# A change to a kernel

A Trainium2 kernel in raw Bass. Each change is traced through the code before it is run; then its result is given, and at the end why.

## The inputs

From the reference program:

~~~python
kernel_name = 'mk_xattn_ffn_d1_seqx_r8_db92a5'
~~~

The reference program's inputs, by name, type and shape:

~~~text
x: float32 [8, 128, 512]
ctx_4096: float32 [8, 128, 512]
L0_xattn_Wq: float32 [512, 4096]
L0_xattn_Wk: float32 [512, 512]
L0_xattn_Wv: float32 [512, 512]
L0_xattn_Wo: float32 [4096, 512]
L0_ffn_weight: float32 [512, 512]
L0_ffn_bias: float32 [512]
L0_ffn_gate_w: float32 [8, 512]
L0_ffn_in_channel_scale: float32 [8, 512]
L0_ffn_out_channel_scale: float32 [8, 512]
~~~

## The kernel

This version passes the check below. Parts that the changes do not touch are left out, as marked.

~~~python
import concourse.bass as bass
from concourse import mybir
from contextlib import ExitStack
HI, LO = 0, 1
TERMS = ((HI, HI), (HI, LO), (LO, HI))
def xattn_ffn(nc, x, ctx, wq, wk, wv, wo, ffn_w, ffn_b, gate_w, in_cs, out_cs, out):
    fp32 = mybir.dt.float32
    f32r = mybir.dt.float32r
    ALU = mybir.AluOpType
    ACT = mybir.ActivationFunctionType
    AX = mybir.AxisListType
    P = 128
    B, T, D = x.shape
    HC = D // P
    HEADS = wq.shape[1] // P
    G = wk.shape[1] // P
    QH = 4
    QUADS = HEADS // G // QH
# ... lines 19 to 22 left out
    NHALF = B // HALF
    UNITS = NHALF * QH
    PRE_UNITS = 2 * B + 2 * G * NHALF
    SCALE = float(P) ** -0.5
    EPS = 1e-5
    OS = 4
    LEAD = 3
    NB = KEYS // 32
    QB = P // 32
    es = ExitStack()
    with es:
        def sb(stack, name, shape, dt=fp32):
            return stack.enter_context(nc.sbuf_tensor(name, shape, dt))
        def sem(name):
            return es.enter_context(nc.semaphore(name))
        k_park = nc.dram_tensor("k_park", (G, P, B, 2, KEYS), fp32).ap()
        v_park = nc.dram_tensor("v_park", (G, P, B, 2, KC, P), fp32).ap()
        p_park = nc.dram_tensor("p_park", (4, QB, P, KC * QH * 32), fp32).ap()
        r_park = nc.dram_tensor("r_park", (4, QB, QH, 32), fp32).ap()
# ... lines 42 to 46 left out
        ident = sb(es, "ident", [P, P])
# ... lines 48 to 63 left out
        with ExitStack() as pre:
# ... lines 65 to 69 left out
            v_stage = sb(pre, "v_stage", [P, 2, G, 2, KC, P], f32r)
            k_stage = sb(pre, "k_stage", [P, 2, HALF, 2, QB, KC, 32], f32r)
            gate_raw = sb(pre, "gate_raw", [P, D])
        with ExitStack() as att:
            p_turned1 = sb(att, "p_turned1", [P, NB, QH, 32])
            with ExitStack() as fin:
# ... lines 76 to 78 left out
                oscale = sb(fin, "oscale", [P, OS, D])
# ... lines 80 to 87 left out
            p_high = sb(att, "p_high", [P, QB, KC, QH * 32], f32r)
            r_all0 = sb(att, "r_all0", [P, P * QH])
            p_low = sb(att, "p_low", [P, 2, QB, KC, QH * 32], f32r)
# ... lines 91 to 103 left out
        PILED, ALONE = (0, 2, 3, 4), (1, 5, 6)
# ... lines 105 to 116 left out
        sgnT = wq_ring[:, 0:2].rearrange("p a s c n -> p (a s c n)").rearrange("p (c n) -> p c n", c=HC)
        ffn_raw = [raw_a[:, c] for c in range(2)] + [yT[:, c].rearrange("p c t -> p (c t)") for c in range(2)]
        bank = [es.enter_context(nc.psum_tensor(f"bank{i}", [P, 512], fp32)) for i in range(8)]
        s_bank, t_bank, proj_bank = bank[0:2], bank[2:4], bank[6:8]
# ... lines 121 to 125 left out
        oscale_bank = [proj_bank[0]] * B
        prod_bank = [proj_bank[1]] * (B - 3) + [wo_bank, s_bank[0]]
# ... lines 128 to 134 left out
        ffn_in = [sem(f"ffn_in{c}") for c in range(HC)]
# ... lines 136 to 143 left out
        wv_hi, wv_lo, wk_hi, wk_lo, wq_hi, wq_lo, wo_hi, wo_lo = (
            sem(n) for n in ("wv_hi", "wv_lo", "wk_hi", "wk_lo", "wq_hi", "wq_lo", "wo_hi", "wo_lo"))
# ... lines 146 to 149 left out
        proj_ready, proj_hi, proj_lo = sem("proj_ready"), sem("proj_hi"), sem("proj_lo")
        sum_ready, x_ready, z2_ready = sem("sum_ready"), sem("x_ready"), sem("z2_ready")
# ... lines 152 to 165 left out
        sgn_step, sgn_ready, sgnt_ready, sgnt_copied, gatet_ready, gatet_copied = (
            sem(n) for n in ("sgn_step", "sgn_ready", "sgnt_ready", "sgnt_copied", "gatet_ready",
# ... lines 168 to 180 left out
        c_units = [(0, 0, proj_bank[0]), (1, 0, proj_bank[1]), (2, 0, x_bank[0]), (3, 0, x_bank[1]),
                   (2, 1, x_bank[0]), (3, 1, x_bank[1]), (0, 1, proj_bank[0]), (1, 1, proj_bank[1])]
        block = es.enter_context(nc.Block())
        def count(g, per_quad, qd, k):
            return g * (QUADS * per_quad) + (per_quad * qd + k)
        def quad_after(g, qd, k):
            return (g, qd + k) if qd + k < QUADS else (g + 1, qd + k - QUADS)
        def step_after(g, qd, t, k):
            return (g, qd, t + k) if t + k < B else (*quad_after(g, qd, 1), t + k - B)
        def pairs(g, qd, t):
            return g * (QUADS * B // 2) + (B // 2 * qd + t // 2 + 1)
        def head_cols(h):
            return slice(h * P, (h + 1) * P)
        def steps(g, qd, k):
            return g * (QUADS * B) + (B * qd + k + 1)
        def number(g, qd):
            return g * QUADS + qd
        def split(q, u):
            return HC + PRODUCTS * (q - 1) + u + 1
        def summed(q, k):
            return 4 * (q - 1) + k + 1
        T2_READ = 8 * (G * QUADS - 2) + 2 * PILED.index(2) + 2
        def queries(q, k):
            return PRE_UNITS + UNITS * q + k
# ... lines 205 to 211 left out
        def _(sp):
# ... lines 213 to 216 left out
            def load_x(b):
                sp.dma_start(acc[:, b, :], x[b]).then_inc(x_in[b], 16)
            def load_c(b):
                sp.dma_start(craw[:, b, :], ctx[b]).then_inc(c_in[b], 16)
            def load_wq(g, quad, c):
                cols = bass.ds(g * (QUADS * QH * P) + quad * QH * P, QH * P)
                sp.dma_start(raw_a[:, c, :], wq_v[:, c, cols]).then_inc(wq_in, 16)
            def load_wo(g, quad, h):
                head = bass.ds(g * (QUADS * QH) + quad * QH + h, 1)
                sp.dma_start(raw_b[:, h, :], wo_v[:, head, :].rearrange("p a n -> p (a n)")
                             ).then_inc(wo_in, 16)
            def load_k(j):
                g, b = divmod(j, QUADS * B)
                sp.dma_start(words(kg[:, j % 2]), k_park[g, :, b % B]).then_inc(k_in[j % 2], 16)
            def load_v(j):
# ... lines 232 to 238 stand in the diff
                sp.dma_start(w_raw[i], wq_v[:, 2 * k:2 * k + 2, cols]).then_inc(block_in[i], 16)
            load_c(0)
            for c in range(HC):
                sp.dma_start(raw_a[:, c, :], wv[c * P:(c + 1) * P, :]).then_inc(wv_in[c], 16)
            load_c(1)
            load_x(0)
            load_x(1)
            for b in range(2, B):
                load_c(b)
                load_x(b)
                if b == 4:
                    sp.dma_start(raw_b[:, :, :], wk.rearrange("(c p) n -> p c n", p=P)
                                 ).then_inc(wk_in, 16)
            sp.dma_start(gate_raw[0:E, :], gate_w).then_inc(gate_in, 16)
            sp.dma_start(bias_b[:, :], ffn_b.rearrange("(a n) -> a n", a=1).broadcast_to((P, D))
                         ).then_inc(bias_in, 16)
            for b in range(B):
                sp.wait_ge(proj_lo, v_units.index((b, 1)) + 1)
# ... lines 257 to 270 left out
            for u in range(G * NHALF):
                g, half = divmod(u, NHALF)
                sp.wait_ge(proj_lo, 2 * B + 2 * u + 2)
# ... lines 274 to 285 left out
            sp.wait_ge(wq_lo, HC)
            for i in range(4):
                load_block(1, i)
            for i in range(2):
                sp.wait_ge(v_parked[i], 16 * (B // 2))
                sp.wait_ge(k_parked[i], 16 * (G * NHALF // 2))
            sp.wait_ge(proj_ready, PRE_UNITS)
            def park_p(g, qd, t):
                for p in range(2):
                    sp.wait_ge(turned[p], steps(g, qd, t + 1))
                sp.dma_start(p_park[t % 4].rearrange("i (r j) e -> (i r) (j e)", j=QB),
# ... lines 297 to 299 left out
                for i in range(QB):
# ... lines 301 to 308 left out
            def fetch_r(g, qd, t):
                sp.wait_ge(r_parked[t % 2], 16 * QB * pairs(g, qd, t))
# ... lines 311 to 329 left out
            def step(g, qd, t, last):
                final = last and qd == QUADS - 1
                first = g == 0 and qd == 0 and t == 0
                q = number(g, qd)
                if not first and not (final and t + 1 >= B):
                    fetch_p(*step_after(g, qd, t, 1))
                if not (final and t + LEAD - 1 >= B):
                    park_p(*step_after(g, qd, t, LEAD - 1))
                if not (final and t + LEAD + 1 >= B):
                    for p in range(2):
                        sp.wait_ge(s_ready[p], steps(*step_after(g, qd, t, LEAD - 1)) + 1)
                    load_k(B * q + t + LEAD + 1)
                if not (final and t + 2 >= B):
                    sp.wait_ge(av_ready, steps(g, qd, t + 1))
                    load_v(B * q + t + 2)
                if not (final and t + 1 >= B):
                    fetch_r(*step_after(g, qd, t, 1))
                if not final:
                    for h in {1: (0, 1), 5: (2,), 6: (3,)}.get(t, ()):
                        sp.wait_ge(wo_lo, count(g, QH, qd, QH))
                        load_wo(*quad_after(g, qd, 1), h)
                    if t in (2, 3, 4, 5) and not last and (q, t) != (0, 2):
                        sp.wait_ge(wq_lo, split(q + 1, {2: 2, 3: 3, 4: 4, 5: 6}[t]))
                        sp.wait_ge(sum_ready, summed(q + 1, 3))
# ... lines 354 to 368 stand in the diff
                        step(g, qd, t, last)
            for g in range(G):
                group(g, g == G - 1)
            for b in range(B - 1):
                sp.wait_ge(out_ready, b + 1)
                sp.dma_start(out[b], acc[:, b, :]).then_inc(out_stored, 16)
            for i in range(2):
                cols = slice(i * (D // 2), (i + 1) * (D // 2))
                sp.wait_ge(half_out, i + 1)
                sp.dma_start(out[B - 1][:, cols], acc[:, B - 1, cols]).then_inc(out_stored, 16)
            sp.wait_ge(out_stored, 16 * (B + 1))
        @block.gpsimd
        def _(pool):
            open_loop(pool, p_lo)
            pool.memset(ident[:, :], 0.0).then_inc(zeroed, 1)
            pool.memset(neg_half[:, :], -0.5).then_inc(const_ready, 1)
# ... lines 385 to 387 left out
            pool.affine_select(out=ident[:, :], in_=ident[:, :], compare_op=ALU.not_equal, fill=1.0,
# ... lines 389 to 431 left out
            for c in range(HC):
# ... lines 433 to 437 left out
                low.then_inc(wq_lo, 1)
# ... lines 439 to 460 left out
            def ffn_add(b):
                pool.wait_ge(scaled_ready, b + 1)
                pool.wait_ge(bias_added, b + 1)
                nc.gpsimd.tensor_tensor(acc[:, b], acc[:, b], oscale[:, b % OS], ALU.add
# ... lines 465 to 471 left out
            def w_sum(q, k):
                if k:
                    pool.wait_ge(sum_ready, summed(q, k - 1))
                if k == 0:
                    if q > 1:
                        pool.wait_ge(wq_lo, split(q - 1, 5))
# ... lines 478 to 482 left out
                    out, left, right, op = w_raw[R21], w_raw[R11], w_raw[R21], ALU.subtract
                elif k == 2:
                    pool.wait_ge(wq_lo, split(q, 0))
                    out, left, right, op = w_raw[R11], s1_sum, w_raw[R11], ALU.subtract
                else:
                    pool.wait_ge(wq_lo, split(q, 1))
                    out, left, right, op = w_raw[R12], w_raw[R12], w_raw[R11], ALU.subtract
                nc.gpsimd.tensor_tensor(out, left, right, op).then_inc(sum_ready, 1)
            def left_rest(q, u):
                slot = q_slot(q, u)
                pool.wait_ge(wq_hi, split(q, u))
                nc.gpsimd.tensor_tensor(slot[:, LO], q_left[u], slot[:, HI], ALU.subtract
                                        ).then_inc(wq_lo, 1)
            def wo_rest(g, qd, h):
                pool.wait_ge(wo_hi, count(g, QH, qd, h + 1))
# ... lines 498 to 504 stand in the diff
                    pool.wait_ge(sgn_ready, c)
                nc.gpsimd.tensor_scalar(yf[:, 0], ffn_raw[c], 0.0, None, ALU.is_lt
                                        ).then_inc(sgn_step, 1)
                pool.wait_ge(sgn_step, 2 * c + 1)
                nc.gpsimd.tensor_scalar(ffn_raw[c], ffn_raw[c], 0.0, None, ALU.is_gt
                                        ).then_inc(sgn_step, 1)
                pool.wait_ge(sgn_step, 2 * c + 2)
                nc.gpsimd.tensor_tensor(ffn_raw[c], ffn_raw[c], yf[:, 0], ALU.subtract
                                        ).then_inc(sgn_ready, 1)
            def step(g, qd, t, last):
                q = number(g, qd)
                if t == 0:
                    for h in range(QH):
                        wo_rest(g, qd, h)
                p_rest(*step_after(g, qd, t, 1))
# ... lines 520 to 530 left out
                if not (last and qd == QUADS - 1):
                    if t == 0 and q > 0:
                        left_rest(q + 1, 2)
                    if t == 1:
                        left_rest(q + 1, 3)
                        if q > 0:
                            w_sum(q + 1, 3)
                    if t == 2:
                        left_rest(q + 1, 4)
                    if t == 3:
                        left_rest(q + 1, 5)
                    if t == 4:
                        left_rest(q + 1, 6)
                if not last:
                    if t == 5:
                        left_rest(q + 2, 0)
                        w_sum(q + 2, 0)
                    if t == 6:
# ... lines 549 to 556 stand in the diff
                    p_rest(g, qd, t + 1)
                make_rstd(B + t - 1)
                if t >= 2:
                    bias_add(t - 2)
                if t >= 4:
                    ffn_add(t - 4)
            def group(g, last):
                for qd in range(QUADS):
                    for t in range(B):
                        if last and qd == QUADS - 1 and t > 0:
                            final_step(t)
                        else:
                            step(g, qd, t, last)
            pool.wait_ge(scales_ready, 1)
            w_sum(1, 0)
            w_sum(1, 1)
            left_rest(1, 0)
            p_rest(0, 0, 0)
            for g in range(G - 1):
# ... lines 576 to 578 left out
            group(G - 1, True)
# ... lines 580 to 588 left out
        def _(act):
            open_loop(act, *exp_ready, p_hi, o_hi)
            def copy(dst, src):
                return nc.scalar.activation(dst, src, ACT.Copy)
            def split_hi(pair, raw, c, sem_):
                copy(pair[:, HI, c, :], raw[:, c, :]).then_inc(sem_, 1)
            def xt_half(b):
                act.wait_ge(xt_ready, b + 1)
                copy(xT[:, HI, :, b * T:(b + 1) * T],
                     t_bank[0][:, :].rearrange("p (c t) -> p c t", c=HC)).then_inc(xt_hi, 1)
            def ct_half(b):
                act.wait_ge(ct_ready, b + 1)
                copy(cT[:, HI, :, b * T:(b + 1) * T],
# ... lines 602 to 607 left out
            def v_half(n):
# ... lines 609 to 612 left out
                copy(v_stage[:, b % 2, :, HI, kc, :],
                     proj_bank[n % 2][:, :].rearrange("p (g d) -> p g d", g=G)).then_inc(proj_hi, 1)
# ... lines 615 to 632 left out
            def xs_half(i):
                n = (T3, T2, T4).index(i)
                act.wait_ge(xs_step, 5 + 2 * n)
                copy(x_sum[:, i, HI], q_tmp[:, 0]).then_inc(xs_hi, 1)
            act.wait_ge(gatet_ready, 1)
            copy(gateT[:, :, :], t_bank[0][:, 0:HC * E].rearrange("p (c e) -> p c e", c=HC)
                 ).then_inc(gatet_copied, 1)
            act.wait_ge(wq_in, 16 * HC)
            for c in range(HC):
                for m in range(2):
                    high = copy(wq_block(m, c // 2)[:, HI, c % 2], raw_a[:, c, 2 * P * m:2 * P * (m + 1)])
                high.then_inc(wq_hi, 1)
            for u in range(G * NHALF):
                if 3 <= u < 6:
# ... lines 647 to 650 left out
                    copy(scales[rows], y[rows]).then_inc(scales_hi, 1)
                if u >= 2:
                    act.wait_ge(k_parked[u % 2], 16 * (u // 2))
                for kc in range(KC):
                    n = 2 * B + 2 * u + kc
                    act.wait_ge(proj_ready, n + 1)
                    copy(k_stage[:, u % 2, :, HI, :, kc, :],
                         proj_bank[n % 2][:, :].rearrange("p (b r j) -> p b j r", b=HALF, j=QB)
# ... lines 659 to 664 left out
            def q_half(u):
                half, h = divmod(u, QH)
                act.wait_ge(proj_ready, PRE_UNITS + u + 1)
                done = 0
                if u == QH - 1:
                    done = T
                    nc.scalar.activation(qT[:, HI, h, 0:T], proj_bank[u % 2][:, 0:T], ACT.Copy,
                                         scale=SCALE).then_inc(first_hi, 1)
                    act.wait_ge(first_lo, 1)
                nc.scalar.activation(qT[:, HI, h, half * 512 + done:(half + 1) * 512],
                                     proj_bank[u % 2][:, done:512], ACT.Copy, scale=SCALE
# ... lines 676 to 689 left out
            def p1_copy(q, h):
                act.wait_ge(x_ready, 8 * (q - 1) + h + 1)
# ... lines 692 to 695 left out
                copy(q_tmp[:, 0, h], x_bank[h][:, :]).then_inc(p1_copied, 1)
            def exps(g, qd, t, p, first=False):
                act.wait_ge(max_ready[p], steps(g, qd, t + 1))
                act.wait_ge(turned[p], steps(g, qd, t))
                if not first:
                    act.wait_ge(rsum_ready, steps(g, qd, t - 1))
                for j in range(2):
                    h = 2 * p + j
                    ins = nc.scalar.activation(prob[:, p, j], s_bank[p][:, j * KEYS:(j + 1) * KEYS],
                                               ACT.Exp, bias=nmax[:, p, j:j + 1],
                                               accum_out=esum[:, t % 2, h:h + 1])
                ins.then_inc(exp_ready[p], 1)
            def p_half(g, qd, t, first=False):
# ... lines 709 to 712 left out
                copy(p_high[:, :].rearrange("p i c q -> p (i c q)"),
                     p_low[:, t % 2].bitcast(fp32).rearrange("p i c q -> p (i c q)")).then_inc(p_hi, 1)
            def left_half(q, u):
# ... lines 716 to 718 left out
                else:
                    act.wait_ge(sum_ready, summed(q, {2: 2, 3: 1, 5: 0, 6: 3}[u]))
                i = PRODUCTS * (q - 1) + u
                if i >= 3:
                    pq, pu = divmod(i - 3, PRODUCTS)
                    if pu in PILED:
                        act.wait_ge(x_ready, 8 * pq + 2 * PILED.index(pu) + 2)
                    else:
                        act.wait_ge(z2_ready, 6 * pq + 2 * ALONE.index(pu) + 2)
                else:
                    act.wait_ge(proj_ready, PRE_UNITS + (6 if i < 2 else 8))
                copy(q_slot(q, u)[:, HI], q_left[u]).then_inc(wq_hi, 1)
            def wo_half(g, qd, h):
                if h == 0:
                    act.wait_ge(wo_in, 16 * count(g, QH, qd, QH))
                if h < QH - 1:
                    act.wait_ge(wo_free, count(g, QH - 1, qd, h + 1))
                else:
                    act.wait_ge(wo_ready, steps(g, qd, 0))
                split_hi(wo_pair, raw_b, h, wo_hi)
            def o_half(g, qd, t):
                act.wait_ge(o_scaled, steps(g, qd, t))
                act.wait_ge(wo_ready, steps(g, qd, t))
                copy(oT[:, HI].rearrange("p h (i q) -> p h i q", i=QB),
# ... lines 743 to 749 stand in the diff
                copy(routeT[:, :], router_bank[b][:, 0:T]).then_inc(routet_copied, 1)
            def oscale_copy(b):
                act.wait_ge(oscale_ready, b + 1)
                if b >= OS:
                    act.wait_ge(out_ready, b - OS + 1)
                act.wait_ge(gfac_ready, b + 1)
                nc.scalar.activation(oscale[:, b % OS], oscale_bank[b][:, :], ACT.Copy,
                                     scale=gfac[:, b:b + 1]).then_inc(oscale_copied, 1)
            def z_half(b):
                act.wait_ge(z_ready, b + 1)
                if b >= 2:
                    act.wait_ge(ffn_ready, b - 1)
                copy(z_pair[:, b % 2, HI], router_bank[b][:, :].rearrange("p (c t) -> p c t", c=HC)
                     ).then_inc(z_hi, 1)
            def yt_copy(b):
# ... lines 765 to 768 left out
                copy(yT[:, b % 2], router_bank[b][:, :].rearrange("p (c t) -> p c t", c=HC)
# ... lines 770 to 774 left out
            def step(g, qd, t, last):
                final, ahead = last and qd == QUADS - 1, step_after(g, qd, t, LEAD)
# ... lines 777 to 783 left out
                exps(*ahead, 0)
                p_half(*step_after(g, qd, t, 1))
                q = number(g, qd)
                if not final:
                    for k in {2: (0, 1), 6: (4,), 7: (6,)}.get(t, ()):
                        c_half(q + 1, k)
                exps(*ahead, 1)
                if q == 0 and t == 0:
                    act.wait_ge(proj_ready, PRE_UNITS + UNITS)
                    copy(x_block(0, 1)[:, HI], q_tmp[:, 1]).then_inc(t1_hi, 1)
                if not final:
# ... lines 795 to 798 left out
                if not final:
# ... lines 800 to 804 left out
                if final:
                    sgn_copy(0)
                    sgn_copy(1)
            def ffn_norm(b):
                i = B + b
                if b == 0:
                    act.wait_ge(sgn_ready, HC)
# ... lines 812 to 816 left out
            def final_step(t):
                g, qd = G - 1, QUADS - 1
# ... lines 819 to 821 left out
                early = 2 < t < B - LEAD
                if early:
                    ffn_norm(t - 1)
                if t == 2:
                    p_half(g, qd, t + 1)
                o_half(g, qd, t)
                if t == 1:
                    p_half(g, qd, t + 1)
                if t >= 2:
                    gate_exp(t - 2)
                if t == 2:
                    exps(g, qd, t + LEAD, 0)
                if t in LATE_NORM:
                    routet_copy(t - 2)
                if not early:
                    ffn_norm(t - 1)
                if t + LEAD < B and t != 2:
# ... lines 839 to 849 stand in the diff
            def group(g, last):
                for qd in range(QUADS):
                    for t in range(B):
                        if last and qd == QUADS - 1 and t > 0:
                            final_step(t)
                        else:
                            step(g, qd, t, last)
            for u in range(QH):
                q_half(u)
            for t in range(LEAD - 1):
                exps(0, 0, t, 0, first=True)
                exps(0, 0, t, 1, first=True)
                q_half(QH + t)
            exps(0, 0, LEAD - 1, 0)
            left_half(1, 0)
            left_half(1, 1)
            p_half(0, 0, 0, first=True)
            exps(0, 0, LEAD - 1, 1)
            q_half(QH + LEAD - 1)
            q_half(QH + LEAD)
            for g in range(G - 1):
                group(g, False)
            group(G - 1, True)
# ... lines 873 to 885 left out
        def _(dve):
# ... lines 887 to 918 left out
            def v_rest(n):
                b, kc = v_units[n]
                dve.wait_ge(proj_hi, n + 1)
                subtract(v_stage[:, b % 2, :, LO, kc, :],
                         proj_bank[n % 2][:, :].rearrange("p (g d) -> p g d", g=G),
                         v_stage[:, b % 2, :, HI, kc, :]).then_inc(proj_lo, 1)
# ... lines 925 to 951 left out
            for u in range(G * NHALF):
# ... lines 953 to 955 left out
                for kc in range(KC):
                    n = 2 * B + 2 * u + kc
                    dve.wait_ge(proj_hi, n + 1)
                    subtract(k_stage[:, u % 2, :, LO, :, kc, :],
                             proj_bank[n % 2][:, :].rearrange("p (b r j) -> p b j r", b=HALF, j=QB),
                             k_stage[:, u % 2, :, HI, :, kc, :]).then_inc(proj_lo, 1)
            def q_rest(u):
                half, h = divmod(u, QH)
                done = 0
                if u == QH - 1:
                    done = T
                    dve.wait_ge(first_hi, 1)
                    nc.vector.scalar_tensor_tensor(qT[:, LO, h, 0:T], proj_bank[u % 2][:, 0:T], SCALE,
                                                   qT[:, HI, h, 0:T], ALU.mult, ALU.subtract
                                                   ).then_inc(first_lo, 1)
                dve.wait_ge(proj_hi, PRE_UNITS + u + 1)
                cols = slice(half * 512 + done, (half + 1) * 512)
                nc.vector.scalar_tensor_tensor(qT[:, LO, h, cols], proj_bank[u % 2][:, done:512], SCALE,
                                               qT[:, HI, h, cols], ALU.mult, ALU.subtract
                                               ).then_inc(proj_lo, 1)
            def c_rest(q, k):
# ... lines 977 to 979 left out
                nc.vector.scalar_tensor_tensor(qT[:, LO, h, cols], src[:, :], SCALE, qT[:, HI, h, cols],
                                               ALU.mult, ALU.subtract).then_inc(proj_lo, 1)
            def c11_add(q, h):
                dve.wait_ge(z2_ready, 6 * (q - 1) + h + 1)
                dve.wait_ge(p1_copied, 2 * (q - 1) + h + 1)
                nc.vector.tensor_tensor(proj_bank[h][:, :], proj_bank[h][:, :], q_tmp[:, 0, h], ALU.add
                                        ).then_inc(c11_added, 1)
            def u2_add(q, h):
                dve.wait_ge(x_ready, 8 * (q - 1) + h + 3)
# ... lines 989 to 994 left out
            def u3_add(q, h):
                dve.wait_ge(x_ready, 8 * (q - 1) + h + 5)
# ... lines 997 to 1000 left out
            def c21_add(q, h):
                dve.wait_ge(x_ready, 8 * (q - 1) + h + 7)
# ... lines 1003 to 1005 left out
            def c22_add(q, h):
                dve.wait_ge(z2_ready, 6 * (q - 1) + h + 3)
                dve.wait_ge(proj_lo, queries(q, h + 3))
                nc.vector.tensor_tensor(x_bank[h][:, :], proj_bank[h][:, :], q_tmp[:, 0, h], ALU.add
                                        ).then_inc(c22_added, 1)
                dve.wait_ge(u3_added, 2 * (q - 1) + h + 1)
                nc.vector.tensor_tensor(q_tmp[:, 1, h], proj_bank[h][:, :], q_tmp[:, 1, h], ALU.add
                                        ).then_inc(u4_added, 1)
            def c12_add(q, h):
                dve.wait_ge(z2_ready, 6 * (q - 1) + h + 5)
                dve.wait_ge(u4_added, 2 * (q - 1) + h + 1)
                nc.vector.tensor_tensor(proj_bank[h][:, :], proj_bank[h][:, :], q_tmp[:, 1, h], ALU.add
# ... lines 1018 to 1022 left out
            def row_recip(g, qd, t, first=False):
# ... lines 1024 to 1027 left out
                if not first:
                    dve.wait_ge(r_parked[t % 2], 16 * QB * (pairs(g, qd, t) - 1))
# ... lines 1030 to 1035 left out
                elif j >= 6:
                    dve.wait_ge(p_parked[j % 2], 16 * (j // 2))
                nc.vector.transpose(
                    turned_place(j)[:, :, 2 * p:2 * p + 2, :].rearrange("p k h q -> p h k q"),
                    prob[:, p].rearrange("p h (k e) -> p h k e", e=32)).then_inc(turned[p], 1)
            def accumulate(g, qd, t):
                dve.wait_ge(wo_ready, steps(g, qd, t + 1))
                nc.vector.tensor_tensor(acc[:, t], wo_bank[:, :], acc[:, t], ALU.add
                                        ).then_inc(acc_ready, 1)
            def o_scale(g, qd, t):
                dve.wait_ge(av_ready, steps(g, qd, t + 1))
                dve.wait_ge(r_in[t % 2], 16 * pairs(g, qd, t))
                nc.vector.tensor_tensor(av_bank[:, :], av_bank[:, :], r_all[t % 2][:, :], ALU.mult
                                        ).then_inc(o_scaled, 1)
            def o_rest(g, qd, t):
                dve.wait_ge(o_hi, steps(g, qd, t + 1))
# ... lines 1052 to 1057 stand in the diff
            def z_make(b):
                dve.wait_ge(iscale_ready, b + 1)
                nc.vector.tensor_tensor(router_bank[b][:, :], router_bank[b][:, :],
                                        yT[:, b % 2].rearrange("p c t -> p (c t)"), ALU.mult
                                        ).then_inc(z_ready, 1)
            def z_rest(b):
                dve.wait_ge(z_hi, b + 1)
                subtract(z_pair[:, b % 2, LO],
                         router_bank[b][:, :].rearrange("p (c t) -> p c t", c=HC),
                         z_pair[:, b % 2, HI]).then_inc(z_lo, 1)
            def gate_max(b):
                dve.wait_ge(logit_ready, b + 1)
                nc.vector.tensor_reduce(gmin[b], router_bank[b][:, 0:E], AX.X, ALU.min
                                        ).then_inc(gmin_ready, 1)
                dve.wait_ge(gmin_ready, b + 1)
                dve.wait_ge(rstd_ready, 2 * (B + b) + 2)
# ... lines 1074 to 1077 left out
            def gate_route(b):
# ... lines 1079 to 1081 left out
                blocks = route3[:, :].bitcast(f32r).rearrange("p (r e) -> p r e", r=4)
                nc.vector.tensor_scalar(blocks[:, 0:2, 0:E],
# ... lines 1084 to 1087 left out
                subtract(blocks[:, 2, 0:E], gexp[b], blocks[:, 0, 0:E]).then_inc(route_ready, 1)
# ... lines 1089 to 1095 left out
            def ffn_scale(b):
                dve.wait_ge(ffn_ready, b + 1)
                dve.wait_ge(oscale_copied, b + 1)
                nc.vector.tensor_tensor(oscale[:, b % OS], prod_bank[b][:, :], oscale[:, b % OS], ALU.mult
                                        ).then_inc(scaled_ready, 1)
            def last_out(b, i):
# ... lines 1102 to 1105 left out
                nc.vector.tensor_tensor(product, product, oscale[:, b % OS, cols], ALU.mult
# ... lines 1107 to 1111 left out
            def step(g, qd, t, last):
                final, ahead = last and qd == QUADS - 1, step_after(g, qd, t, LEAD)
                q = number(g, qd)
                if t == 5 and not final:
# ... lines 1116 to 1121 left out
                if not final:
# ... lines 1123 to 1134 left out
                if not final:
# ... lines 1136 to 1140 left out
                        u2_add(q + 1, 1)
                        c_rest(q + 1, 0)
                    if t == 3:
                        u3_add(q + 1, 0)
                        u3_add(q + 1, 1)
                    if t == 4:
                        c21_add(q + 1, 0)
                        c21_add(q + 1, 1)
                    if t == 5:
                        c22_add(q + 1, 0)
                    if t == 6:
                        c12_add(q + 1, 0)
                    if t == 7:
                        c12_add(q + 1, 1)
                        c_rest(q + 1, 5)
                turn(*ahead, 1)
# ... lines 1157 to 1162 stand in the diff
                    accumulate(g, qd, t - 1)
                    if t >= 3:
                        z_make(t - 3)
                        ffn_stats(t - 1)
                    o_scale(g, qd, t)
                    if t > 1:
                        gate_max(t - 2)
                    if t >= 3:
                        z_rest(t - 3)
                    o_rest(g, qd, t)
                    if t == 1:
                        ffn_stats(t - 1)
                else:
                    z_make(t - 3)
                    accumulate(g, qd, t - 1)
                    o_scale(g, qd, t)
# ... lines 1179 to 1182 left out
                    gate_route(t - 2)
                if t + LEAD >= B:
                    ffn_stats(t - 1)
                if t + LEAD < B:
                    row_max(g, qd, t + LEAD, 0)
                if t == 2:
                    ffn_stats(t - 1)
                if t >= 2 and t not in LATE_NORM:
                    gate_route(t - 2)
                if t + LEAD < B:
                    row_max(g, qd, t + LEAD, 1)
                    turn(g, qd, t + LEAD, 0)
                if t >= 2:
                    gate_factor(t - 2)
                if 3 <= t < B - 1:
                    ffn_scale(t - 3)
# ... lines 1199 to 1204 stand in the diff
                        dve.wait_ge(route3_zeroed, 1)
                    for t in range(B):
                        if last and qd == QUADS - 1 and t > 0:
                            final_step(t)
                        else:
                            step(g, qd, t, last)
            dve.wait_ge(zeroed, 3)
            for u in range(QH):
                q_rest(u)
            for t in range(LEAD):
                row_max(0, 0, t, 0)
                row_max(0, 0, t, 1)
                turn(0, 0, t, 0)
                turn(0, 0, t, 1)
                row_recip(0, 0, t, first=t < 2)
                q_rest(QH + t)
            q_rest(QH + LEAD)
            for g in range(G - 1):
                group(g, False)
            group(G - 1, True)
            accumulate(G - 1, QUADS - 1, B - 1)
# ... lines 1226 to 1244 left out
        def _(pe):
# ... lines 1246 to 1255 left out
            def xt_transpose(b):
                pe.wait_ge(y_ready, b + 1)
                pe.wait_ge(xt_lo, b)
                for c in range(HC):
                    last = nc.tensor.transpose(t_bank[0][:, c * T:(c + 1) * T],
                                               y[:, b % 2, c * P:(c + 1) * P], ident[:, :])
                last.then_inc(xt_ready, 1)
            def ct_transpose(b):
                pe.wait_ge(c_in[b], 16)
                pe.wait_ge(ct_lo, b)
                for c in range(HC):
                    last = nc.tensor.transpose(t_bank[1][:, c * T:(c + 1) * T],
                                               craw[:, b, c * P:(c + 1) * P], ident[:, :])
                last.then_inc(ct_ready, 1)
            pe.wait_ge(const_ready, 2)
            def keep_running(count):
                for _ in range(count):
                    nc.tensor.matmul(wo_bank[:, :], scales[:, 0, 0:P], scales[:, 0, :], start=True, stop=True)
            def first_unit():
                n = 0
                pe.wait_ge(ct_hi, 1)
                for a, w, c in ((HI, HI, 0), (LO, HI, 0), (HI, HI, 1), (LO, HI, 1), (HI, LO, 0), (HI, HI, 2),
# ... lines 1278 to 1285 left out
                    last = nc.tensor.matmul(proj_bank[0][:, :], cT[:, a, c, 0:T], wv_pair[:, w, c, :],
# ... lines 1287 to 1289 left out
            def v_unit(n, turned_between=None):
# ... lines 1291 to 1294 left out
                if n >= 2:
                    pe.wait_ge(proj_lo, n - 1)
                done = 0
                for a, w in ((HI, HI), (LO, HI), (HI, LO)):
# ... lines 1299 to 1302 left out
                    for c in range(HC):
                        last = nc.tensor.matmul(proj_bank[n % 2][:, :], src[:, a, c, b * T:(b + 1) * T],
# ... lines 1305 to 1325 left out
            for c in range(HC):
                last = nc.tensor.matmul(t_bank[0][:, c * E:(c + 1) * E],
                                        gate_raw[0:E, c * P:(c + 1) * P], ident[0:E, 0:E],
# ... lines 1329 to 1331 left out
            for u in range(G * NHALF):
                g, half = divmod(u, NHALF)
                for kc, src in enumerate((cT, xT)):
                    n = 2 * B + 2 * u + kc
                    pe.wait_ge(proj_lo, n - 1)
                    product(proj_bank[n % 2][:, :],
# ... lines 1338 to 1340 left out
            def q_unit(u):
                half, h = divmod(u, QH)
                pe.wait_ge(wq_lo, QH)
                pe.wait_ge(proj_lo, PRE_UNITS + u - 1)
                product(proj_bank[u % 2][:, :],
# ... lines 1346 to 1348 left out
            def q_product(q, u, heads):
                piled = u in PILED
                left, right = q_slot(q, u), q_right[u]
                for h in heads:
                    done = 2 * (q - 1) + h + 1
                    pe.wait_ge(wq_lo, split(q, u))
                    if u == 0:
                        if q > 1:
                            pe.wait_ge(proj_lo, queries(q - 1, h + 5))
                    elif u == 1:
                        pe.wait_ge(proj_lo, queries(q - 1, h + 7))
# ... lines 1360 to 1366 left out
                    elif u == 5:
                        pe.wait_ge(proj_lo, queries(q, h + 1))
# ... lines 1369 to 1373 left out
                    for a, b in ((HI, HI), (LO, HI), (HI, LO)):
                        for c in range(2):
                            last = nc.tensor.matmul((x_bank if piled else proj_bank)[h][:, :],
# ... lines 1377 to 1379 left out
                    last.then_inc(x_ready if piled else z2_ready, 1)
            def scores(g, qd, t, p):
                if g == 0 and qd == 0 and t == 0 and p == 1:
                    pe.wait_ge(proj_lo, PRE_UNITS + QH - 1)
                    pe.wait_ge(first_lo, 1)
                elif t % HALF == 0:
                    q = number(g, qd)
                    if q > 0 and t == HALF:
                        pe.wait_ge(proj_lo, queries(q, (UNITS, UNITS - 2)[p]))
                    else:
                        pe.wait_ge(proj_lo, queries(q, QH * (t // HALF) + 2 * p + 2))
# ... lines 1391 to 1414 left out
            def project_first(g, qd, t, heads):
                pe.wait_ge(acc_ready, steps(g, qd, t))
                pe.wait_ge(o_hi, steps(g, qd, t + 1))
                for h in heads:
                    for w in (HI, LO):
                        if t == 0 and w == LO:
                            pe.wait_ge(wo_lo, count(g, QH, qd, h + 1))
                        elif t == 0:
                            pe.wait_ge(wo_hi, count(g, QH, qd, h + 1))
# ... lines 1424 to 1429 left out
                    if t == B - 1:
                        last.then_inc(wo_free, 1)
            def project_out(g, qd, t, heads):
                if heads[0] == 0:
                    pe.wait_ge(acc_ready, steps(g, qd, t))
                    pe.wait_ge(o_hi, steps(g, qd, t + 1))
                    pe.wait_ge(o_lo, steps(g, qd, t + 1))
                for h in heads:
                    if t == 0:
                        pe.wait_ge(wo_lo, count(g, QH, qd, h + 1))
                    for s, w in TERMS:
                        last = nc.tensor.matmul(
                            wo_bank[:, :], oT[:, s, h, :], wo_pair[:, w, h, :],
                            start=((s, w) == TERMS[0] and h == 0),
                            stop=((s, w) == TERMS[-1] and h == QH - 1))
                    if t == B - 1 and h < QH - 1:
# ... lines 1446 to 1461 stand in the diff
                    pe.wait_ge(exp_ready[1], steps(G - 1, QUADS - 1, B))
                elif b >= 2:
                    pe.wait_ge(z_lo, b - 1)
                for c in range(HC):
                    last = nc.tensor.transpose(router_bank[b][:, c * T:(c + 1) * T],
                                               yf[:, b % 2, c * P:(c + 1) * P], ident[:, :])
                last.then_inc(yt_ready, 1)
            def logits(b):
                pe.wait_ge(yt_copied, b + 1)
                for c in range(HC):
                    last = nc.tensor.matmul(router_bank[b][:, 0:E], yT[:, b % 2, c, :],
                                            gateT[:, c, :], start=(c == 0), stop=(c == HC - 1))
                last.then_inc(logit_ready, 1)
            def route_transpose(b):
                pe.wait_ge(route_ready, b + 1)
                nc.tensor.transpose(router_bank[b][:, 0:T], route3[:, :], ident[:, :]
                                    ).then_inc(routet_ready, 1)
            def channel_scales(b):
# ... lines 1480 to 1485 left out
                if b == 0:
                    pe.wait_ge(sgnt_copied, HC)
# ... lines 1488 to 1491 left out
            def ffn_product(b, parts=(HI, LO)):
                for s in parts:
                    if s == LO:
                        pe.wait_ge(z_lo, b + 1)
                    else:
                        if b == 0:
                            pe.wait_ge(sgnt_copied, HC)
                        elif b < B - 3:
                            pe.wait_ge(scaled_ready, b)
                        elif b == B - 3:
                            pe.wait_ge(acc_ready, steps(G - 1, QUADS - 1, B))
                        else:
                            pe.wait_ge(exp_ready[0], steps(G - 1, QUADS - 1, B))
                        pe.wait_ge(z_hi, b + 1)
                    for c in range(HC):
                        last = nc.tensor.matmul(prod_bank[b][:, :], z_pair[:, b % 2, s, c, :],
                                                sgnT[:, c, :], start=(s == HI and c == 0),
# ... lines 1509 to 1511 left out
            def last_product(b):
                half = D // 2
                pe.wait_ge(z_lo, B - 2)
                for s in (HI, LO):
                    pe.wait_ge((z_hi, z_lo)[s], b + 1)
                    for i in range(2):
                        for c in range(HC):
                            last = nc.tensor.matmul(last_prod[i][:, 0:half], z_pair[:, b % 2, s, c, :],
                                                    sgnT[:, c, i * half:(i + 1) * half],
                                                    start=(s == HI and c == 0),
                                                    stop=(s == LO and c == HC - 1))
                        if s == LO:
                            last.then_inc(half_ready, 1)
            def step(g, qd, t, last):
                final, ahead = last and qd == QUADS - 1, step_after(g, qd, t, LEAD)
                attend(g, qd, t)
                scores(*ahead, 0)
                if not final:
                    q = number(g, qd) + 1
                    if t < PRODUCTS - 1:
                        q_product(q, t, (0, 1))
                    else:
                        q_product(q, PRODUCTS - 1, (t - (PRODUCTS - 1),))
                scores(*ahead, 1)
                if final:
                    project_first(g, qd, t, (0, 1))
# ... lines 1538 to 1546 stand in the diff
                if t + LEAD >= B:
                    ffn_product(t - 3, (HI,))
                if t >= 2:
                    logits(t - 2)
# ... lines 1551 to 1559 stand in the diff
                if t >= 2:
                    route_transpose(t - 2)
                if t not in LATE_ROWS:
                    y_transpose(t - 1)
                project_out(g, qd, t, (2, 3))
                if t == 2:
                    channel_scales(t - 2)
                if t in LATE_ROWS:
                    y_transpose(t - 1)
                if t > 2:
                    channel_scales(t - 2)
            def group(g, last):
                for qd in range(QUADS):
                    for t in range(B):
                        if last and qd == QUADS - 1 and t > 0:
                            final_step(t)
# ... lines 1576 to 1579 left out
            for t in range(LEAD):
# ... lines 1581 to 1583 left out
            q_unit(QH + LEAD)
            pe.wait_ge(gatet_copied, 1)
            for g in range(G - 1):
                group(g, False)
            pe.wait_ge(scales_ready, 1)
            group(G - 1, True)
# ... lines 1590 to 1620 left out
~~~

## The check

Each version is built for the chip and then run in the instruction-level simulator with its race detector on. The run must end, and the outputs must be finite and agree with the reference within bounds. A version can fail by a data race, a semaphore race, a deadlock, NaN or inf, wrong values, a read of memory that it has not written, or a refusal by the build. The simulator fills memory that was never written with NaN and refuses most reads of bytes that still belong to an earlier tile.

## Change 1, to the kernel above

~~~diff
--- before.py
+++ after.py
@@ -232,7 +232,10 @@
                 g, b = divmod(j, QUADS * B)
                 sp.dma_start(words(vg[:, j % 2]), v_park[g, :, b % B]).then_inc(v_in[j % 2], 16)
             def load_ffn(c):
-                sp.dma_start(ffn_raw[c], ffn_w[c * P:(c + 1) * P, :]).then_inc(ffn_in[c], 16)
+                blocks = ffn_w.rearrange("(j s) (c i r) -> c i s j r", s=32, c=HC, r=32)[c]
+                for i in range(QB):
+                    sp.dma_start(ffn_raw[c][32 * i:32 * i + 32].rearrange("s (j r) -> s j r", r=32), blocks[i]
+                                 ).then_inc(ffn_in[c], 16)
             def load_block(q, i):
                 m, k = BLOCKS[i]
                 cols = slice(q * (QH * P) + 2 * P * m, q * (QH * P) + 2 * P * (m + 1))
@@ -354,15 +357,13 @@
                         if (q, t) == (0, 3):
                             load_block(q + 2, R11)
                         load_block(q + 2, (R11, R21, R22, R12)[t - 2])
-                    if last and t == 2:
-                        sp.wait_ge(wq_lo, split(q + 1, 3))
-                        sp.wait_ge(sum_ready, summed(q + 1, 3))
-                        load_ffn(0)
-                        load_ffn(1)
-                    if last and t == 3:
-                        sp.wait_ge(x_ready, T2_READ)
-                        load_ffn(2)
-                        load_ffn(3)
+                    if last and 2 <= t < 2 + HC:
+                        if t == 2:
+                            sp.wait_ge(wq_lo, split(q + 1, 3))
+                            sp.wait_ge(sum_ready, summed(q + 1, 3))
+                        if t == 4:
+                            sp.wait_ge(x_ready, T2_READ)
+                        load_ffn(t - 2)
             def group(g, last):
                 for qd in range(QUADS):
                     for t in range(B):
@@ -498,7 +499,7 @@
                 nc.gpsimd.tensor_tensor(wo_pair[:, LO, h, :], raw_b[:, h, :], wo_pair[:, HI, h, :],
                                         ALU.subtract).then_inc(wo_lo, 1)
             def sgn(c):
-                pool.wait_ge(ffn_in[c], 16)
+                pool.wait_ge(ffn_in[c], 16 * QB)
                 if c == 0:
                     pool.wait_ge(x_ready, T2_READ)
                 else:
@@ -549,8 +550,8 @@
                         w_sum(q + 2, 1)
                         w_sum(q + 2, 2)
                         left_rest(q + 2, 1)
-                if last and qd == QUADS - 2 and 3 <= t < 3 + HC:
-                    sgn(t - 3)
+                if last and qd == QUADS - 2 and 4 <= t < 4 + HC:
+                    sgn(t - 4)
             def final_step(t):
                 g, qd = G - 1, QUADS - 1
                 if t + 1 < B:
@@ -743,7 +744,7 @@
                      av_bank[:, :].rearrange("p (i h q) -> p h i q", i=QB, h=QH)).then_inc(o_hi, 1)
             def sgn_copy(c):
                 act.wait_ge(sgnt_ready, c + 1)
-                copy(sgnT[:, c, :], proj_bank[c % 2][:, :]).then_inc(sgnt_copied, 1)
+                copy(sgnT[:, c, :], oscale[:, c]).then_inc(sgnt_copied, 1)
             def routet_copy(b):
                 act.wait_ge(routet_ready, b + 1)
                 act.wait_ge(oscale_ready, b)
@@ -839,11 +840,11 @@
                     exps(g, qd, t + LEAD, 0)
                 if 2 < t < B - 1:
                     p_half(g, qd, t + 1)
+                if t + LEAD < B:
+                    exps(g, qd, t + LEAD, 1)
                 if t == 1:
                     sgn_copy(2)
                     sgn_copy(3)
-                if t + LEAD < B:
-                    exps(g, qd, t + LEAD, 1)
                 if t >= 2 and t not in LATE_NORM:
                     routet_copy(t - 2)
                 yt_copy(t - 1)
@@ -1052,6 +1053,11 @@
                 subtract(oT[:, LO].rearrange("p h (i q) -> p h i q", i=QB),
                          av_bank[:, :].rearrange("p (i h q) -> p h i q", i=QB, h=QH),
                          oT[:, HI].rearrange("p h (i q) -> p h i q", i=QB)).then_inc(o_lo, 1)
+            def sgn_turn(c):
+                dve.wait_ge(sgn_ready, c + 1)
+                dve.wait_ge(x_ready, 8 * (G * QUADS - 1))
+                dve.wait_ge(z2_ready, 6 * (G * QUADS - 1))
+                nc.vector.transpose(oscale[:, c], ffn_raw[c]).then_inc(sgnt_ready, 1)
             def ffn_stats(b):
                 dve.wait_ge(acc_ready, steps(G - 1, QUADS - 1, b + 1))
                 layer_stats(B + b, b)
@@ -1157,6 +1163,9 @@
                 row_recip(*ahead)
                 if not final:
                     accumulate(g, qd, t)
+                else:
+                    sgn_turn(0)
+                    sgn_turn(1)
             def final_step(t):
                 g, qd = G - 1, QUADS - 1
                 if t + LEAD < B:
@@ -1199,6 +1208,9 @@
                 if t + LEAD < B:
                     turn(g, qd, t + LEAD, 1)
                     row_recip(g, qd, t + LEAD)
+                if t == 1:
+                    sgn_turn(2)
+                    sgn_turn(3)
             def group(g, last):
                 for qd in range(QUADS):
                     if last and qd == QUADS - 1:
@@ -1446,16 +1458,6 @@
                         last.then_inc(wo_free, 1)
                 if heads[-1] == QH - 1:
                     last.then_inc(wo_ready, 1)
-            def sgn_transpose(c):
-                pe.wait_ge(sgn_ready, HC)
-                if c >= 2:
-                    pe.wait_ge(sgnt_copied, c - 1)
-                else:
-                    pe.wait_ge(proj_lo, count(G - 1, UNITS, QUADS - 1, PRE_UNITS + UNITS))
-                for r in range(HC):
-                    last = nc.tensor.transpose(proj_bank[c % 2][:, r * P:(r + 1) * P],
-                                               ffn_raw[r][:, c * P:(c + 1) * P], ident[:, :])
-                last.then_inc(sgnt_ready, 1)
             def y_transpose(b):
                 pe.wait_ge(y_ready, B + b + 1)
                 if b == B - 1:
@@ -1538,9 +1540,6 @@
                     project_out(g, qd, t, (2, 3))
                 else:
                     project_out(g, qd, t, (0, 1, 2, 3))
-                if final:
-                    sgn_transpose(0)
-                    sgn_transpose(1)
             def final_step(t):
                 g, qd = G - 1, QUADS - 1
                 attend(g, qd, t)
@@ -1551,9 +1550,6 @@
                 if t + LEAD < B:
                     scores(g, qd, t + LEAD, 0)
                     scores(g, qd, t + LEAD, 1)
-                if t == 1:
-                    sgn_transpose(2)
-                    sgn_transpose(3)
                 if LEAD <= t < B - 1:
                     ffn_product(t - 3, (HI, LO) if t + LEAD < B else (LO,))
                 project_first(g, qd, t, (0, 1))
~~~

### Trace

1. The hunks, in order.
   - `load_ffn`: one row-block DMA becomes QB=4 DMAs into 32-partition bands of `ffn_raw[c]`; each adds 16 to `ffn_in[c]`.
   - SP step: `load_ffn(0..3)` move to t=2,3,4,5, with the `T2_READ` wait at t=4.
   - `sgn`: waits for `16 * QB`.
   - Pool step: `sgn(c)` moves from t=3..6 to t=4..7.
   - `sgn_copy`: source `proj_bank[c % 2]` becomes `oscale[:, c]`.
   - ACT `final_step`: `exps(..., 1)` now precedes `sgn_copy(2)`, `sgn_copy(3)`.
   - DVE: new `sgn_turn(c)`, a transpose from `ffn_raw[c]` into `oscale[:, c]`, incrementing `sgnt_ready`; called for 0,1 at the end of final t=0 and 2,3 at the end of final t=1.
   - PE: `sgn_transpose` and its four calls go, with its waits on `sgn_ready`, `sgnt_copied` and `proj_lo`.

2. Sizes. Each query unit writes 512 columns per half and a chunk of `yT` is a 512-word row, so D=512, HC=4, T=128, HALF=4. `final_step` and the t=7 branches give B=8. Group steps guarded by `last` call `load_ffn` in every non-final quad, and `sgn` runs at `QUADS - 2`; these match at QUADS=2.

3. Is the loaded layout right? Take W=`ffn_w`. The rearrange has j of 16, s=32, c=4, i=4, r=32. So `ffn_raw[c][32i+s, 32j+r] = W[32j+s, 128c+32i+r]`. The Trainium skill's VectorE page says the DVE transpose works on independent 32×32 blocks. Block (i,j) becomes `oscale[32i+r, c, 32j+s] = W[32j+s, 128c+32i+r]`, that is `[p, n] = W[n, 128c+p]`. The removed code gave column `rP+q`, partition p from `ffn_raw[r][q, cP+p] = W[rP+q, 128c+p]`. They agree; for example c=1, p=37, n=70 gives W[70,165] on both routes (i=1, r=5, j=2, s=6). The sign operation is elementwise, so it commutes with the new layout.

4. Legality. The DMA destination is 32 partitions × 16 × 32 and the source has the same shape, with partition as dim 0. The destination bands are disjoint. `ffn_raw` previously fed a PE transpose against fp32 `ident` into an fp32 bank, and `oscale` is fp32, so the DVE transpose has one 4-byte dtype. Its 128 and 512 are multiples of 32. The ACT copy writes `sgnT` from SBUF instead of PSUM, which is allowed.

5. Can `ffn_in[c]` be met early? Four DMAs share it, and partial increments mix. The only printed wait is `16 * QB` = 64, the full total, so every byte has landed. No intermediate value is waited for.

6. SP timing. For the last group's first quad, q+1 = GQ-1 where GQ = G*QUADS. At t=2 the same two waits stand before `load_ffn(0)`. `load_ffn(1)` follows at t=3 on the same queue, later than before. `T2_READ = 8*(GQ-2)+4` is product 2 of quad GQ-1, both heads. It stands at t=4 before `load_ffn(2)`, and `load_ffn(3)` follows. PE issues that product at its t=2. No load became earlier than in the printed passing order.

7. Pool timing. `sgn(3)` runs at t=7, and its load is at SP t=5. SP step 5 waits for scores of step 8 (PE step 5), `av_ready` of step 5 and the parking of r; none need Pool t=7. The scratch `yf[:, 0]` is protected from ACT by `act.wait_ge(sgn_ready, HC)` in `ffn_norm(0)`. No cycle.

8. `sgn_turn(0)` waits `sgn_ready` 1, `x_ready` 8*(GQ-1) and `z2_ready` 6*(GQ-1). Products run for quads 1..GQ-1, with 4 piled × 2 and 3 alone × 2, so those are exactly the totals, reached by PE at t=7 of the previous quad. The waits are reachable, and they prove PE has finished reading `wq_ring`. That replaces the ordering PE's own queue gave `sgnT`, which lies on `wq_ring[:, 0:2]`: ACT writes `sgnT` only after `sgnt_ready`.

9. Deadlock at final t=1? DVE must pass `turn(g, qd, 4, 1)` before `sgn_turn(2)`. That turn needs the probabilities of step 4, p=1, from ACT `exps(g, qd, 4, 1)`. ACT issues it before `sgn_copy(2)` in the new order; in the old order this would have been a cycle. `exps` needs `rsum_ready` for step 3, which DVE's `row_recip(*ahead)` gives at t=0 before `sgn_turn(0)`. DVE's `o_rest(1)` needs `o_half(1)`, earlier on ACT. `ffn_stats(0)` on DVE precedes these and feeds ACT's `ffn_norm(0)`. PE issues `scores(4)` without any sgn wait. No cycle appears.

10. At final t=0, DVE reaches `sgn_turn(0)` after `turn(*ahead, 1)` and `row_recip`; ACT has issued `exps(*ahead, 1)` before `sgn_copy(0)`. This closes too.

11. Does anything overwrite `ffn_raw[2]` or `[3]`, which are `yT[:, 0]` and `yT[:, 1]`, while DVE still reads? `yt_copy(0)` is on ACT at t=1 after `sgn_copy(2)` and `sgn_copy(3)`. Those wait `sgnt_ready` 3 and 4, so both DVE reads have completed. `yt_copy(1)` comes at t=2. Closed by `act.wait_ge(sgnt_ready, c + 1)`.

12. The removed PE wait on `proj_lo`: who now orders PE's next writes of `proj_bank` after DVE's `c_rest` reads? At final t=1, `scores(g, qd, 4, 0)` meets `t == HALF` with q>0 and waits `queries(q, UNITS)`, all units. `channel_scales(0)` comes at t=2 and also waits `sgnt_copied` HC. `ffn_product(0)` is later and waits the same. `y_transpose(0)` at t=1 also follows those scores. The banks stay ordered.

13. `oscale` reuse. `oscale_copy(0)` writes slot 0 after `oscale_ready`, which comes from PE after `sgnt_copied` reached 4. All four ACT reads have then ended, and DVE's writes before them. Slots 1..3 follow. `ffn_scale(0)` waits `oscale_copied`. Closed.

14. What lies under `oscale` before final t=0? It is in `fin`, whose space is reused by later `att` tensors, in part in omitted lines 80-87 and 91-103. Passing code first wrote slot 0 around t=2 and slot 3 around t=5; now all four are written at t=0 and 1. `p_high`, `p_low` and `r_all0` remain live past t=5, so the passing code could not have them under `oscale`. Projection temporaries are the plausible neighbours: `x_sum` is read by PE and covered by the new `x_ready`/`z2_ready` waits, and `q_tmp` is last read by DVE in `c12_add`. A tensor dying between t=1 and t=5 cannot be excluded, as the deciding lines are left out.

15. DVE neighbours: `sgn_turn` consumes nothing from the preceding DVE instruction and has one input, so neither a stale same-engine read nor the two-quadrant hang arises. No SBUF is added.

16. Weighing. Layout, counts, queue order and bank reuse all close. The riskiest new access is the early write of `oscale[:, c]`; the printed waits on `x_ready` and `z2_ready` close it for products' operands, with the overlay itself unseen. Next is `ffn_raw[2]` against `yt_copy(0)`, closed by `sgnt_ready`. The forecast is a pass, with a residual chance of a race in the overlay.

Verdict before the run: it passes the check (chance of passing: 77 in 100).

### Result

The version passed the check. It also gave the right result on a Trainium2 chip.

## Why change 1 passed

A near version deadlocked:

~~~text
DeadlockException: Deadlock detected!
simulate(): machine quiescent with 35 timeline(s) still parked — deadlock:
  core 0 I-10280: parked on SemWait { wait: SyncWait { sync_type: semaphore, id: 223, ant_name: Some("yt_copied"), wait_mode: sem_ge_imm, wait_value: Some(1), wait_reg: None }, receive_overhead_ns: 29 }
  core 0 I-1418: parked on SemWait { wait: SyncWait { sync_type: semaphore, id: 196, ant_name: Some("turned1"), wait_mode: sem_ge_imm, wait_value: Some(62), wait_reg: None }, receive_overhead_ns: 0 }
[cut]
~~~

From that version to this one:

~~~diff
--- before.py
+++ after.py
@@ -841,9 +841,9 @@
                 if 2 < t < B - 1:
                     p_half(g, qd, t + 1)
+                if t + LEAD < B:
+                    exps(g, qd, t + LEAD, 1)
                 if t == 1:
                     sgn_copy(2)
                     sgn_copy(3)
-                if t + LEAD < B:
-                    exps(g, qd, t + LEAD, 1)
                 if t >= 2 and t not in LATE_NORM:
                     routet_copy(t - 2)
~~~

The weakest place is final t=1, where ACT and DVE each need the other. `sgn_copy(2)` waits for `sgnt_ready` 3, given by `sgn_turn(2)`. DVE issues that after `turn(g, qd, t + LEAD, 1)`, which reads the `prob` written by `exps(g, qd, t + LEAD, 1)` on ACT. Here `exps(..., 1)` stands before `sgn_copy(2)`, so the turn, then `sgn_turn(2)` and `sgn_turn(3)`, then both copies can follow.

The near version put the copies first. ACT then stopped at `sgn_copy(2)` with the exps behind it, and DVE stopped at the turn with `sgn_turn(2)` behind it. The message fits: `yt_copied` 1 is PE's `logits(0)` waiting for `yt_copy(0)`, which ACT issues after the copies. `turned1` 62 is likely a wait for the p=1 turn of final step 4: `park_p` waits `steps(g, qd, t + 1)`, which is 62 at t=4 if there are 8 quads. The printed part does not name the ACT and DVE waits; that pair comes from the code.

Before the change PE's `sgn_transpose` fed the copies and did not wait for DVE's turn, so the old ACT order was safe. The deciding rule comes from the code's waits and the in-order ACT and VectorE queues stated by the Trainium skill's PSUM page.

The trace in hindsight. The forecast was right. Step 9 decided it: it named the cycle of the old ACT order and the move that removes it, and the near run bears this out. Two step numbers in it are off by one, and neither changes the verdict. Step 7 reads `steps(g, qd, t + 1)` on `av_ready` as step t. Read the same way, the `s_ready` wait at SP step 5 is for the scores of step 7 (PE step 4), whose `kg` slot the next load reuses, and not of step 8. Likewise in step 9 the `rsum_ready` wait of `exps` for step 4, `steps(g, qd, t - 1)`, is for step 2, which used the same `esum[:, t % 2]` slot, and not for step 3. Both true waits are met earlier than the trace says. Recounted: 64 for `ffn_in`, 8 and 6 products per quad for `x_ready` and `z2_ready`, and W[70,165] for the transpose example.

Step 14 rested on left-out lines for what lies under `oscale`, and its "around t=2" and "around t=5" were guesses, since the `oscale_copy` calls are not printed. Step 2's quad count was inferred. The clean race-detector run settles the overlay doubt for the simulator; the chip run shows a right result there, not the absence of every race.

To carry over. When a producer moves from one in-order engine to another, list what the new engine must finish before it reaches the producer, and check that the consumer's engine issues its inputs to that work before it waits for the result.
